# A change to a kernel

A Trainium2 kernel in raw Bass. Each change is traced through the code before it is run; then its result is given, and at the end why.

## The inputs

From the reference program:

~~~python
kernel_name = 'mk_adaln_ffn_d4_seqx_r4_4dc4d3'
~~~

The reference program's inputs, by name, type and shape:

~~~text
x: float32 [32, 64, 1024]
cond_512: float32 [32, 128]
L0_cond_weights: float32 [4, 64, 64, 3]
L0_cond_biases: float32 [4, 64]
L0_cond_mod_w: float32 [4, 64, 128]
L0_cond_mod_b: float32 [4, 64]
L0_ffn_weight: float32 [1024, 1024]
L0_ffn_bias: float32 [1024]
L1_cond_weights: float32 [4, 64, 64, 3]
L1_cond_biases: float32 [4, 64]
L1_cond_mod_w: float32 [4, 64, 128]
L1_cond_mod_b: float32 [4, 64]
L1_ffn_base_w: float32 [1024, 1024]
L1_ffn_base_b: float32 [1024]
L1_ffn_A: float32 [64, 1024]
L1_ffn_B: float32 [16, 1024, 64]
L1_ffn_router_w: float32 [16, 1024]
L2_cond_weights: float32 [4, 64, 64, 3]
L2_cond_biases: float32 [4, 64]
L2_cond_mod_w: float32 [4, 64, 128]
L2_cond_mod_b: float32 [4, 64]
L2_ffn_W_base: float32 [1024, 1024]
L2_ffn_b_base: float32 [1024]
L2_ffn_W_router: float32 [8, 1024]
L2_ffn_b_router: float32 [8]
L2_ffn_lora_A: float32 [8, 1024, 16]
L2_ffn_lora_B: float32 [8, 16, 1024]
L3_cond_weights: float32 [4, 64, 64, 3]
L3_cond_biases: float32 [4, 64]
L3_cond_mod_w: float32 [4, 64, 128]
L3_cond_mod_b: float32 [4, 64]
L3_ffn_U1: float32 [1024, 256]
L3_ffn_V1: float32 [256, 5504]
L3_ffn_U2: float32 [2752, 256]
L3_ffn_V2: float32 [256, 1024]
L3_ffn_b1: float32 [5504]
L3_ffn_b2: float32 [1024]
~~~

## The kernel

This version passes the check below. Parts that the changes do not touch are left out, as marked.

~~~python
import itertools
from contextlib import ExitStack
import numpy as np
import concourse.bass as bass
from concourse import mybir
F32 = mybir.dt.float32
F32R = mybir.dt.float32r
BF16 = mybir.dt.bfloat16
I32 = mybir.dt.int32
U32 = mybir.dt.uint32
ALU = mybir.AluOpType
ACT = mybir.ActivationFunctionType
AX_X = mybir.AxisListType.X
AX_XY = mybir.AxisListType.XY
RED = bass.bass_isa.ReduceOp
DEPTH = 4
P = 128
B = 32
C = 64
L = 1024
NP = B // 2
KB = L // P
HALF = 512
STYLE = 128
NCONV = 4
TAPS = 3
# ... lines 27 to 45 left out
        self.sem, self.n = sem, 0
# ... lines 47 to 56 left out
def by_planes(t):
    return t.rearrange("p (m s) -> p s m", s=2)
def in_planes(t):
    return t.rearrange("p (s m) -> p s m", s=2)
# ... lines 61 to 64 left out
    for ahead in (2, 1, 0):
# ... lines 66 to 70 left out
def take_edges(g, XE, p, row, one):
    planes = in_planes(row)
    carry_over(g, XE[:, bass.ds(p, 1), 0, 2:XW].rearrange("p a (m s) -> p (a s) m", s=2), planes[:, :, 0:4],
               one)
    return carry_over(g, XE[:, bass.ds(p, 1), 2, 0:XW - 2].rearrange("p a (m s) -> p (a s) m", s=2),
                      planes[:, :, HALF - 4:HALF], one)
class Constants:
    def __init__(self, tile):
        self.XE = tile("XE", [P, NP, 3, XW])
        self.ones = tile("ones", [P, 1])
        self.ident = tile("ident", [P, P])
# ... lines 82 to 88 left out
        self.c_part = [tile("c_hi", [P, CW], F32R), tile("c_lo", [P, CW], F32R)]
        self.xin = tile("xin", [P, 2, HALF])
        self.c_raw = tile("c_raw", [P, CW])
# ... lines 92 to 102 left out
def program(nc, d, xs):
    with ExitStack() as root:
        sems = {}
        def sem(name):
            if name not in sems:
                sems[name] = root.enter_context(nc.semaphore(name))
            return sems[name]
        steps = {n: Steps(sem("steps_" + n)) for n in ("dve", "pool", "act")}
        ps = root.enter_context(nc.psum_tensor("ps", [P, 8, HALF], F32))
        K = Constants(lambda name, shape, dt=F32: root.enter_context(nc.sbuf_tensor(name, shape, dt)))
        packs = packed(xs[4])
        nbuf = 0
        for layer in range(DEPTH):
            with ExitStack() as keep:
                kept = {}
                def keep_sb(name, shape, dt):
                    kept[name] = keep.enter_context(nc.sbuf_tensor(f"{name}_{layer}", shape, dt))
                if layer == 0:
                    keep_sb("H_all", [P, NP, L], F32)
                    keep_sb("wq", [P, KB, L], BF16)
                    keep_sb("hmax", [P, NP], F32)
# ... lines 124 to 129 stand in the diff
                    keep_sb("res", [P, NP, R1], F32)
                    keep_sb("b_raw", [P, AHEAD, L], F32)
                if layer == 3:
                    keep_sb("pt_hi", [P, 2, B * C], F32R)
                    keep_sb("pt_lo", [P, 2, B * C], F32R)
                    keep_sb("v1", [P, 2, 2, 2, P], F32)
                    keep_sb("v1_hi", [P, 2, 2, 2, P], F32R)
                    keep_sb("v1_lo", [P, 2, 2, 2, P], F32R)
                    keep_sb("u2", [P, 2, RANK], F32)
                    keep_sb("u2_hi", [P, 2, RANK], F32R)
                    keep_sb("u2_lo", [P, 2, RANK], F32R)
                    keep_sb("b1", [P, 2, 2 * NIB], F32)
                    keep_sb("v2", [P, 2, L], F32)
                    keep_sb("v2_hi", [P, 2, L], F32R)
# ... lines 144 to 153 stand in the diff
                    nbuf += 1
                if layer == 3:
                    gated_ffn(nc, d, xs[nbuf], xs[nbuf + 1], kept, sem, steps, ps)
                    nbuf += 1
def prepare(nc, d, x_src, packs, K, kept, sem, steps, ps):
    with ExitStack() as ctx:
        def sb(name, shape, dt=F32):
            return ctx.enter_context(nc.sbuf_tensor("p_" + name, shape, dt))
        style = sb("style", [P, B])
        mod_w = sb("mod_w", [P, DEPTH, NCONV, 2, C])
        mod_b = sb("mod_b", [P, DEPTH, NCONV])
        wT = sb("wT", [P, DEPTH, NCONV, TAPS, C])
        w1n = sb("w1n", [P, DEPTH, TAPS, C])
        sq = sb("sq", [C, DEPTH, NCONV, TAPS, C])
        wsq = sb("wsq", [C, DEPTH, NCONV, 2, C])
        S = sb("S", [P, DEPTH, NCONV, B])
        S2 = sb("S2", [P, DEPTH, NCONV, B])
        var = sb("var", [P, DEPTH, NCONV, B])
# ... lines 172 to 182 stand in the diff
            sem("p_" + s) for s in (
                "style_loaded", "wt_loaded", "rest_loaded", "style_ps", "demod_in", "demod_ps", "var_ready", "std_ready",
                "zeros_ready", "sq_ready", "c3_ready", "c3t_ps", "act_built", "dve_built", "pool_built",
                "packed_away"))
        hi0_ready = sem("p_hi0_ready")
        xnat_loaded, xpl_ready, x_loaded = sem("l0_xnat_loaded"), sem("l0_xpl_ready"), sem("l0_x_loaded")
        n_style, n_wt, n_rest = 16 * (2 + 3 * DEPTH), 16 * 2 * DEPTH, 16 * 4 * DEPTH
# ... lines 190 to 194 left out
        def _(sp):
            sp.dma_start(style[:, :], d["style"]).then_inc(style_loaded, 16)
            for l in range(DEPTH):
                w = d[f"c{l}_mod_w"].rearrange("s (i c) -> s i c", i=NCONV)
                sp.dma_start(mod_w[:, l, :, :, :],
                             w.unsqueeze(2).broadcast_to([P, NCONV, 2, C])).then_inc(style_loaded, 16)
                for rows in (lo, hi):
                    sp.dma_start(mod_b[rows, l, :], d[f"c{l}_mod_b"]).then_inc(style_loaded, 16)
            sp.dma_start(K.ident[:, :], d["ident"]).then_inc(style_loaded, 16)
            sp.dma_start(kept["xnat"][:, :], x_src[0:P, :]).then_inc(xnat_loaded, 16)
            for l in range(DEPTH):
                for rows in (lo, hi):
                    sp.dma_start(K.cbias[rows, l, :], d[f"c{l}_bias"]).then_inc(rest_loaded, 16)
            rows = x_src.rearrange("(n p) l -> p n l", p=P)
            sp.wait_ge(zeros_ready, 1)
            sp.dma_start(K.XE[:, :, 0, 2:XW], rows[:, :, 0:XW - 2]).then_inc(sem("l0_xe_loaded"), 16)
            sp.dma_start(K.XE[:, :, 2, 0:XW - 2], rows[:, :, L - XW + 2:L]).then_inc(sem("l0_xe_loaded"), 16)
            sp.wait_ge(xpl_ready, 1)
            for s in range(2):
# ... lines 214 to 219 stand in the diff
            for l in range(1, DEPTH):
                sp.dma_start(packs[l - 1], c_full[:, l, :]).then_inc(packed_away, 16)
        @block.tensor
        def _(pe):
            pe.wait_ge(style_loaded, n_style)
            for l in range(DEPTH):
# ... lines 226 to 231 left out
            for l in range(DEPTH):
# ... lines 233 to 246 left out
        def _(act):
# ... lines 248 to 287 left out
            nc.scalar.activation(K.c_part[0][:, :], c_full[:, 0, :], ACT.Copy).then_inc(hi0_ready, 1)
        @block.vector
        def _(dve):
            def step(ins):
                steps["dve"](dve, ins)
# ... lines 293 to 364 left out
        def _(pool):
            def step(ins):
                steps["pool"](pool, ins)
# ... lines 368 to 373 left out
            carry_over(g, kept["xpl"][:, :, :], by_planes(kept["xnat"][:, :]), K.ones[:, :]).then_inc(xpl_ready, 1)
# ... lines 375 to 379 left out
            step(g.tensor_scalar(down[:, 0, :, :, :], wT[:, :, 3, :, :], 0.125, 1.0, ALU.mult, ALU.mult))
            step(g.tensor_scalar(down[:, 1, :, :, :], wT[:, :, 3, :, :], 0.375, 1.0, ALU.mult, ALU.mult))
            one, three = down[:, 0], down[:, 1]
            e = [sec(C4, t, lo, 0, C) for t in range(TAPS)]
            o = [sec(C4, t, hi, 0, C) for t in range(TAPS)]
# ... lines 385 to 391 left out
            copy(o[2], one[hi, :, 2, :])
            for t in range(TAPS):
                copy(sec(C4, t + 1, both, C, P), sec(C4, t, both, 0, C))
# ... lines 395 to 400 stand in the diff
    r0 = g0 - NP
    lay = f"l{layer}_"
    with_ffn = layer in (1, 2)
    with ExitStack() as ctx:
        def sb(name, shape, dt=F32):
            return ctx.enter_context(nc.sbuf_tensor(lay + name, shape, dt))
        def sb2(name, shape):
            return [sb(name + "_hi", shape, F32R), sb(name + "_lo", shape, F32R)]
        XE, ones, ident, c_part, c_raw, xin, Z = K.XE, K.ones, K.ident, K.c_part, K.c_raw, K.xin, K.Z[:, layer]
# ... lines 410 to 412 left out
        EY = sb("EY", [P, 3, 2, B])
        Xs = sb2("x", [P, 2, HALF + 2])
        Us = sb2("u", [P, 2, HALF + 4])
        Zs = sb2("z", [P, 2, TAPS, C])
        As = [sb("a_hi", [P, 2, 6 * C], F32R), sb("a_lo", [P, 2, 4 * C], F32R)]
# ... lines 418 to 424 stand in the diff
            qv = sb("qv", [P, HALF])
            qm = sb("qm", [P, HALF])
        else:
            stage = kept["b_raw"] if layer == 1 else sb("stage", [P, SLOTS, KB * SMALL[2] if layer == 2 else L])
        if with_ffn:
            carrier = sb("carrier", [P, 3])
            bias = sb("bias", [P, L])
# ... lines 432 to 460 left out
        with ExitStack() as early:
# ... lines 462 to 473 left out
            bias_n = sb_early("bias_n", [P, L]) if with_ffn else None
# ... lines 475 to 480 left out
        if with_ffn:
            xr = sb("xr", [P, L])
# ... lines 483 to 514 left out
        zeros_ready, chi_ready, clo_ready = sem("zeros_ready"), sem("chi_ready"), sem("clo_ready")
# ... lines 516 to 526 left out
        c_loaded = sem("c_loaded")
# ... lines 528 to 534 left out
        if layer == 0:
            half_loaded, xnat_loaded, xpl_ready, xe_loaded = (sem(lay + s) for s in (
# ... lines 537 to 543 left out
        if with_ffn:
            bias_loaded, small_read, ffn_done, xr_loaded, xr_biased, xo_ready, x_stored = (sem(s) for s in (
# ... lines 546 to 550 left out
        def _(sp):
            def load_next(p, free):
                sp.wait_ge(xl_ready, free)
                load_planes(sp, xin, x_loaded, x_src, p)
            def load_natural(p):
                if not (isinstance(p, int) and p == 0):
                    sp.wait_ge(xpl_ready, p)
                sp.dma_start(xnat[:, :], x_src[bass.ds(p * P, P), :]).then_inc(xnat_loaded, 16)
            def spread(p, free):
                sp.wait_ge(xpl_ready, p + 1)
                if free is not None:
                    sp.wait_ge(xl_ready, free)
                for s in range(2):
# ... lines 564 to 569 stand in the diff
                sp.dma_start(staged(k), chunks[k][0]).then_inc(chunk_loaded[k % SLOTS], 16)
            def load_pack():
                sp.dma_start(c_raw[:, :], pack).then_inc(c_loaded, 16)
            def load_residual(p):
                sp.dma_start(xr[:, :], x_src[bass.ds(p * P, P), :]).then_inc(xr_loaded, 16)
            def store(p):
                sp.wait_ge(xo_ready, r0 + p + 1)
                sp.dma_start(x_dst[bass.ds(p * P, P), :], xr[:, :]).then_inc(x_stored, 16)
            if with_ffn:
                sp.dma_start(bias_n[:, :], d[f"ffn{layer}_bias"].partition_broadcast(P)).then_inc(bias_loaded, 16)
            if layer == 1:
                sp.dma_start(iota[:, :], d["count16"].partition_broadcast(P)).then_inc(side[4], 16)
            if layer == 2:
                sp.dma_start(rank[:, :], d["count8"].partition_broadcast(P)).then_inc(side[4], 16)
                sp.dma_start(router_bias[:, :], d["ffn2_router_bias"].partition_broadcast(P)).then_inc(side[4], 16)
            for k in range(min(2, len(chunks))):
                load_chunk(k)
            if layer == 0:
                def load_blocks(a, b):
                    for k in range(a, b):
# ... lines 590 to 595 stand in the diff
                load_natural(2)
                load_blocks(1, AHEAD_W)
                spread(2, 4)
# ... lines 599 to 606 left out
            if with_ffn:
                sp.wait_ge(clo_ready, layer)
                load_pack()
                sp.wait_ge(c_loaded, 16 * (layer + 1))
                sp.wait_ge(ey_ready, n)
                load_residual(0)
            def iteration(p, first, ahead):
                if layer == 0:
                    if not first:
                        sp.wait_ge(side[2], p)
                    sp.dma_start(stage[:, :],
                                 d["ffn0_w_halves"][bass.ds(p * P, P), :]).then_inc(half_loaded, 16)
                if with_ffn and not first:
                    store(p - 1)
                if ahead > 1 and layer == 0 and not first:
                    spread(p + 2, 2 * (g0 + p) + 4)
                    if ahead > 2:
# ... lines 624 to 629 stand in the diff
                        sp.wait_ge(xe_taken, p)
                    load_residual(p)
            if layer == 3:
                for i in range(2):
                    load_gated(sp, d, kept, sem(f"f_w_loaded{i}"), i, i, P)
                sp.dma_start(kept["b1"][:, :, :],
                             d["ffn3_b1"].rearrange("p (g n) -> p g n", g=2)).then_inc(sem("f_const_loaded"), 16)
# ... lines 637 to 642 stand in the diff
                for k in range(AHEAD):
                    sp.dma_start(kept["b_raw"][:, k, :],
                                 d["ffn1_b"][k * P:(k + 1) * P, :]).then_inc(sem("e_b_ahead"), 16)
            if layer == 2:
                sp.wait_ge(xl_ready, 2 * (g0 + NP))
                load_planes(sp, xin, x_loaded, x_dst, 0)
# ... lines 649 to 652 left out
        def _(pe):
# ... lines 654 to 729 left out
            def weights_g(p):
                pe.wait_ge(al_ready, 2 * (g0 + p) + 2)
                if with_ffn and not (isinstance(p, int) and p < 2):
                    pe.wait_ge(xo_ready, r0 + p - 1)
# ... lines 734 to 875 left out
        def _(act):
# ... lines 877 to 898 left out
            def cross_g(p):
                act.wait_ge(g_done, 2 * (g0 + p) + 2)
                wait_pos(act, gl_ready, g0 + p)
                nc.scalar.activation(g_f[0:C, :, C:HALF], ps[C:P, 5:7, 0:TAPS7], ACT.Copy).then_inc(g_crossed, 1)
                nc.scalar.activation(g_f[C:P, :, 0:TAPS7], ps[0:C, 5:7, C:HALF], ACT.Copy).then_inc(g_crossed, 1)
            def split_g(p):
                act.wait_ge(g_summed, g0 + p + 1)
                nc.scalar.activation(Gs[0][:, :, :], g_f[:, :, :], ACT.Copy).then_inc(gh_ready, 1)
            def read_h(p, h):
                act.wait_ge(m_done, 2 * (g0 + p) + h + 1)
                nc.scalar.activation(hs[:, h, :], ps[:, 3 + h, :], ACT.Identity,
                                     bias=EY[:, 1, 0, bass.ds(h * NP + p, 1)],
                                     scale=dem3e[:, bass.ds(h * NP + p, 1)]).then_inc(hs_ready, 1)
            def split_h(p):
# ... lines 913 to 917 left out
                nc.scalar.activation(dst.rearrange("p k (h c) -> p h k c", h=2),
                                     ps[:, 3:5, :].rearrange("p h (k c) -> p h k c", c=C),
                                     ACT.Copy).then_inc(hh_ready, 1)
            def chunk(k):
                act.wait_ge(chunk_loaded[k % SLOTS], 16 * loads_of(k))
                nc.scalar.activation(chunks[k][1][0], staged(k), ACT.Copy).then_inc(chunk_hi, 1)
            def tail(p):
# ... lines 925 to 928 left out
                if layer == 2:
                    act.wait_ge(side[1], side0[1] + p + 1)
                    nc.scalar.activation(gsp[0][:, :], ps[:, 7, 3 * P:4 * P], ACT.Copy).then_inc(side[2], 1)
                if layer == 3:
                    act.wait_ge(small_done, r0 + p + 1)
                    nc.scalar.activation(pr[:, :], ps[:, 7, 0:RANK], ACT.Copy).then_inc(side[0], 1)
            def tail_p(p):
                act.wait_ge(side[1], side0[1] + p + 1)
                nc.scalar.activation(kept["pt_hi"][:, :, bass.ds(p * P, P)],
                                     ps[:, 7, 2 * P:4 * P].rearrange("p (r t) -> p r t", r=2),
                                     ACT.Copy).then_inc(side[2], 1)
            def next_weights():
                act.wait_ge(c_loaded, 16 * (layer + 1))
                act.wait_ge(c0_done, 2 * (g0 + NP))
                nc.scalar.activation(c_part[0][:, :], c_raw[:, :], ACT.Copy).then_inc(chi_ready, 1)
# ... lines 944 to 958 left out
            def quantise(i):
                act.wait_ge(half_loaded, 16 * (i + 1))
                act.wait_ge(side[3], i + 1)
                nc.scalar.activation(qv[:, :], stage[:, :], ACT.Copy, scale=wr[:, :]).then_inc(side[2], 1)
# ... lines 963 to 987 left out
            def iteration(p, first, ahead):
                if first:
                    first_pair()
                    return
# ... lines 992 to 997 stand in the diff
                    quantise(p - 1)
                read_h(p, 0)
                if ahead:
# ... lines 1001 to 1004 left out
                if ahead:
# ... lines 1006 to 1009 left out
                if ahead:
# ... lines 1011 to 1020 left out
            if layer == 3:
                act.wait_ge(sem("f_w_loaded0"), 48)
                nc.scalar.activation(kept["v1_hi"][:, 0, :, :, :].rearrange("p r g i -> p (r g) i"),
                                     kept["v1"][:, 0, :, :, :].rearrange("p r g i -> p (r g) i"),
                                     ACT.Copy).then_inc(sem("f_w_hi"), 1)
                nc.scalar.activation(kept["u2_hi"][:, 0, :], kept["u2"][:, 0, :], ACT.Copy).then_inc(sem("f_w_hi"), 1)
                tail_p(NP - 1)
        @block.vector
        def _(dve):
            def step(ins):
                steps["dve"](dve, ins)
# ... lines 1032 to 1035 left out
            def split_x(p):
                for h in range(2):
                    dve.wait_ge(xh_ready, 2 * (g0 + p) + h + 1)
                    v.scalar_tensor_tensor(Xs[1][:, h, 1:HALF + 1], xin[:, h, :], column(s_x, p, h),
                                           Xs[0][:, h, 1:HALF + 1].bitcast(F32), ALU.mult,
                                           ALU.subtract).then_inc(xl_ready, 1)
            def split_z(p):
                for h in range(2):
                    dve.wait_ge(zh_ready, 2 * (g0 + p) + h + 1)
                    v.scalar_tensor_tensor(Zs[1][:, h, :, :].rearrange("p k c -> p (k c)"),
                                           Z[:, :, :].rearrange("p k c -> p (k c)"), column(s_v, p, h),
                                           Zs[0][:, h, :, :].rearrange("p k c -> p (k c)").bitcast(F32), ALU.mult,
                                           ALU.subtract).then_inc(zl_ready, 1)
            def read_a(p):
                dve.wait_ge(ah_ready, 2 * (g0 + p) + 2)
                for h in range(2):
                    v.scalar_tensor_tensor(As[1][:, h, :], ps[:, 2, h * 4 * C:(h + 1) * 4 * C], column(s_p, p, h),
                                           As[0][:, h, C:5 * C].bitcast(F32), ALU.mult, ALU.subtract).then_inc(al_ready, 1)
            def read_u(p, h):
                dve.wait_ge(uh_ready, 2 * (g0 + p) + h + 1)
                v.scalar_tensor_tensor(Us[1][:, h, 1:HALF + 1], ps[:, h, :], column(s_u, p, h),
                                       Us[0][:, h, 1:HALF + 1].bitcast(F32), ALU.mult,
                                       ALU.subtract).then_inc(ul_ready, 1)
# ... lines 1059 to 1061 left out
            def split_g(p):
                dve.wait_ge(gh_ready, g0 + p + 1)
                v.tensor_tensor(Gs[1][:, :, :], g_f[:, :, :], Gs[0][:, :, :].bitcast(F32),
                                ALU.subtract).then_inc(gl_ready, 1)
            def split_h(p):
                dve.wait_ge(hh_ready, g0 + p + 1)
                if layer > 0:
                    parts = [hsp[i][:, :, :].rearrange("p k (h c) -> p k h c", h=2) for i in range(2)]
                    v.tensor_tensor(parts[1], ps[:, 3:5, :].rearrange("p h (k c) -> p k h c", c=C),
                                    parts[0].bitcast(F32), ALU.subtract).then_inc(hl_ready, 1)
# ... lines 1072 to 1075 left out
            def next_weights():
                dve.wait_ge(chi_ready, layer + 1)
                v.tensor_tensor(c_part[1][:, :], c_raw[:, :], c_part[0][:, :].bitcast(F32),
                                ALU.subtract).then_inc(clo_ready, 1)
            todo = iter(range(POOL_CHUNKS, len(chunks)))
            def some_chunks(count):
                for k in itertools.islice(todo, count):
                    dve.wait_ge(chunk_hi, ch0 + k + 1)
                    v.tensor_tensor(chunks[k][1][1], staged(k), chunks[k][1][0].bitcast(F32),
                                    ALU.subtract).then_inc(lo_by_dve, 1)
# ... lines 1086 to 1154 left out
            def tail(p):
# ... lines 1156 to 1187 left out
                if layer == 2:
# ... lines 1189 to 1215 left out
                    v.tensor_tensor(gsp[1][:, :], ps[:, 7, 3 * P:4 * P], gsp[0][:, :].bitcast(F32),
                                    ALU.subtract).then_inc(side[3], 1)
                    dve.wait_ge(side[3], side0[3] + p + 1)
                    v.tensor_copy(tau[:, 0:1], tau[:, 0:1]).then_inc(small_read, 1)
                if with_ffn:
                    dve.wait_ge(ffn_done, r0 + p + 1)
                    dve.wait_ge(xr_biased, r0 + p + 1)
                    x2 = xr[:, :].rearrange("p (s c m) -> p s c m", s=2, c=2)
                    v.tensor_tensor(x2, ps[:, 5:7, :].rearrange("p c (m s) -> p s c m", s=2), x2, ALU.add).then_inc(xo_ready, 1)
            def tail_p(p):
                dve.wait_ge(side[2], side0[2] + p + 1)
                cols = bass.ds(p * P, P)
                v.tensor_tensor(kept["pt_lo"][:, :, cols],
                                ps[:, 7, 2 * P:4 * P].rearrange("p (r t) -> p r t", r=2),
                                kept["pt_hi"][:, :, cols].bitcast(F32), ALU.subtract).then_inc(side[3], 1)
# ... lines 1231 to 1235 left out
            def quantise(i):
# ... lines 1237 to 1246 left out
                v.tensor_tensor(dst.rearrange("p a m -> p (a m)"), qv[:, :], qm[:, :],
                                ALU.subtract).then_inc(side[3], 1)
            def first_pair():
# ... lines 1250 to 1261 left out
                if layer == 0:
                    dve.wait_ge(side[0], KB)
                    v.tensor_reduce(qm[:, 0:1], wamax[:, :], AX_X, ALU.max).then_inc(side[4], 1)
# ... lines 1265 to 1278 left out
            def iteration(p, first, ahead):
# ... lines 1280 to 1282 left out
                if ahead:
                    read_a(p + 1)
                    split_x(p + 1)
                if ahead > 1:
# ... lines 1287 to 1292 stand in the diff
                        split_g(p + 1)
                if layer == 3:
                    tail_p(p - 1)
                if ahead:
                    read_u(p + 1, 0)
                split_h(p)
                if ahead:
# ... lines 1300 to 1302 left out
                elif with_ffn:
                    next_weights()
# ... lines 1305 to 1309 left out
            if layer == 3:
                dve.wait_ge(sem("f_w_hi"), 1)
                v.tensor_tensor(kept["v1_lo"][:, 0, :, :, :].rearrange("p r g i -> p (r g) i"),
                                kept["v1"][:, 0, :, :, :].rearrange("p r g i -> p (r g) i"),
                                kept["v1_hi"][:, 0, :, :, :].rearrange("p r g i -> p (r g) i").bitcast(F32),
                                ALU.subtract).then_inc(sem("f_w_lo"), 1)
                dve.wait_ge(sem("f_w_hi"), 2)
                v.tensor_tensor(kept["u2_lo"][:, 0, :], kept["u2"][:, 0, :], kept["u2_hi"][:, 0, :].bitcast(F32),
                                ALU.subtract).then_inc(sem("f_w_lo"), 1)
                tail_p(NP - 1)
        @block.gpsimd
        def _(pool):
            def step(ins):
                steps["pool"](pool, ins)
# ... lines 1324 to 1330 left out
            for t in Us:
                step(g.memset(t[:, :, 0:1].bitcast(F32), 0.0))
                last = g.memset(t[:, :, HALF + 1:HALF + 4].bitcast(F32), 0.0)
# ... lines 1334 to 1339 left out
            step(g.memset(ve_f[:, :, :], 0.0))
            g.memset(EY[:, :, :, :], 0.0).then_inc(zeros_ready, 1)
            if layer == 0:
# ... lines 1343 to 1350 stand in the diff
                g.tensor_tensor(chunks[k][1][1], staged(k), chunks[k][1][0].bitcast(F32),
                                ALU.subtract).then_inc(lo_by_pool, 1)
            if with_ffn:
                pool.wait_ge(bias_loaded, 16 * n)
                step(g.tensor_copy(in_planes(bias[:, :]), by_planes(bias_n[:, :])))
            for k in range(min(POOL_CHUNKS, len(chunks))):
                chunk(k)
            pool.wait_ge(ey_ready, n)
            def patch(p):
                for h in range(2):
                    pool.wait_ge(hs_ready, 2 * (g0 + p) + h + 1)
                    carry_over(g, hs[:, h, :].rearrange("p (a b) -> p a b", b=2)[:, 0:HALF // 2:HALF // 2 - 1, :],
                               EY[:, 0:3:2, :, bass.ds(h * NP + p, 1)].rearrange("p s m a -> p s (m a)"),
                               ones[:, :]).then_inc(hs_patched, 1)
            def iteration(p, first, ahead):
# ... lines 1366 to 1371 stand in the diff
                if layer == 2:
# ... lines 1373 to 1379 stand in the diff
            return ctx.enter_context(nc.sbuf_tensor("q_" + name, shape, dt))
        amax = sb("amax", [P, 2])
        inv = sb("inv", [P, 3])
# ... lines 1383 to 1398 stand in the diff
        def turns(eng, body):
            body(0, 0, True)
            body(1, 1, True)
            with eng.Fori(1, NP // 2) as j:
                for s in range(2):
# ... lines 1404 to 1412 stand in the diff
            load(0, 0)
            load(1, 1)
            with sp.Fori(0, NP // 2 - 1) as j:
# ... lines 1416 to 1419 left out
            load_planes(sp, K.xin, sem("x_loaded"), x_dst, 0)
            store(NP - 2, 0)
            store(NP - 1, 1)
            for s in range(2):
# ... lines 1424 to 1450 stand in the diff
                    act.wait_ge(quant_ready, p - 1)
                nc.scalar.activation(value[:, s, :].unsqueeze(1), H_all[:, bass.ds(p, 1), :], ACT.Copy,
                                     scale=inv[:, 1:2]).then_inc(value_ready, 1)
            turns(act, body)
        @block.vector
# ... lines 1456 to 1465 stand in the diff
            dve.wait_ge(inv_ready, 1)
            def quantise(p, s, first):
                dve.wait_ge(value_ready, p + 1)
                v.tensor_scalar(magic[:, s, :].bitcast(I32), value[:, s, :].bitcast(I32), 0x7F800000, None,
                                ALU.bitwise_and).then_inc(mask_ready, 1)
                dve.wait_ge(mask_ready, p + 1)
                v.tensor_scalar(magic[:, s, :], magic[:, s, :], 2.0 ** -6, 1.5 * 2 ** 20, ALU.max,
                                ALU.mult).then_inc(magic_ready, 1)
                dve.wait_ge(magic_ready, p + 1)
                v.tensor_tensor(value[:, s, :], value[:, s, :], magic[:, s, :], ALU.add).then_inc(sum_ready, 1)
                dve.wait_ge(sum_ready, p + 1)
                if not first:
                    dve.wait_ge(mm_done, p - 1)
                v.tensor_tensor(quant[:, s, :, :].rearrange("p k t -> p (k t)"), value[:, s, :],
# ... lines 1480 to 1492 stand in the diff
            finish(0, 0, True)
            quantise(2, 0, False)
            finish(1, 1, True)
            with dve.Fori(1, NP // 2 - 1) as j:
# ... lines 1497 to 1500 left out
            quantise(NP - 1, 1, False)
            finish(NP - 2, 0, False)
# ... lines 1503 to 1508 stand in the diff
                    pe.wait_ge(xo_ready, p - 1)
                for k in range(KB):
                    for o in range(2):
                        mm = nc.tensor.matmul(ps[:, 2 * s + o, :], quant[:, s, k, :],
                                              wq[:, k, o * HALF:(o + 1) * HALF],
                                              start=(k == 0), stop=(k == KB - 1))
                mm.then_inc(mm_done, 1)
            turns(pe, body)
def expert_delta(nc, d, x_src, x_dst, K, kept, sem, steps, ps):
    comb, res = kept["comb"], kept["res"]
    with ExitStack() as ctx:
        def sb(name, shape, dt=F32):
            return ctx.enter_context(nc.sbuf_tensor("e_" + name, shape, dt))
        ident = K.ident
# ... lines 1523 to 1526 left out
        xr = sb("xr", [P, 2, L])
        xo = sb("xo", [P, 2, L])
        b_dram = d["ffn1_b"].rearrange("(k p) o -> k p o", p=P)
        (b_hi, b_lo, g_ready, t_done, gh_ready, gl_ready, mm_done, xo_ready, edges_taken) = (
            sem("e_" + s) for s in ("b_hi", "b_lo", "g_ready", "t_done", "gh_ready", "gl_ready",
                                    "mm_done", "xo_ready", "edges_taken"))
        loaded, xr_loaded, stored = ([sem(f"e_{n}{s}") for s in range(2)] for n in (
# ... lines 1534 to 1538 left out
        def _(sp):
            def load(p, s):
                sp.dma_start(xr[:, s, :], x_src[bass.ds(p * P, P), :]).then_inc(xr_loaded[s], 16)
            def store(p, s):
                sp.wait_ge(xo_ready, p + 1)
                sp.dma_start(x_dst[bass.ds(p * P, P), :], xo[:, s, :]).then_inc(stored[s], 16)
# ... lines 1545 to 1553 left out
            load_planes(sp, K.xin, sem("x_loaded"), x_dst, 0)
# ... lines 1555 to 1559 left out
        def _(pe):
# ... lines 1561 to 1569 left out
            def product(p, s, first):
                pe.wait_ge(gl_ready, p + 1)
                if not first:
                    pe.wait_ge(xo_ready, p - 1)
# ... lines 1574 to 1680 left out
def gated_ffn(nc, d, x_src, x_dst, kept, sem, steps, ps):
    pt = [kept["pt_hi"], kept["pt_lo"]]
    T = B * C // 2
    NT = T // P
    with ExitStack() as ctx:
        def sb(name, shape, dt=F32):
            return ctx.enter_context(nc.sbuf_tensor("f_" + name, shape, dt))
        v1, u2, b1, v2 = (kept[n] for n in ("v1", "u2", "b1", "v2"))
        v1sp, u2sp, v2sp = ([kept[n + "_hi"], kept[n + "_lo"]] for n in ("v1", "u2", "v2"))
        bias_n = sb("bias_n", [P, L])
        bias = sb("bias", [P, L])
# ... lines 1692 to 1695 left out
        xr = sb("xr", [P, NT, L])
        xo = sb("xo", [P, 2, L])
# ... lines 1698 to 1705 left out
        xr_loaded = [sem(f"f_xr_loaded{k}") for k in range(NT // 2)]
# ... lines 1707 to 1742 left out
        def _(pe):
            for half in range(2):
# ... lines 1745 to 1774 left out
                def body(i, n, s, first, short):
                    for g in range(2):
                        gate_up(n, s, g, short)
                        if not first:
                            project(i - 1, n - 1, 1 - s, g, False)
# ... lines 1780 to 1799 left out
        def _(act):
# ... lines 1801 to 1813 left out
            def silu(i, n, g, m):
                act.wait_ge(gu_done, 2 * n + g + 1)
                nc.scalar.activation(gate[0:m, g, :], ps[0:m, 2 * g, :], ACT.Silu,
                                     bias=b1[0:m, 0, bass.ds(2 * i + g, 1)]).then_inc(silu_ready, 1)
# ... lines 1818 to 1824 left out
            for half in range(2):
                def body(i, n, s, first, short):
                    m = rows_of(short)
                    next_short = isinstance(i, int) and i == NIB - 2
                    silu(i, n, 0, m)
                    if not short:
                        split_v1(n + 1, 1 - s, next_short)
                    act_hi(n, 0, m)
                    silu(i, n, 1, m)
                    act_hi(n, 1, m)
                    if not short:
                        split_u2(n + 1, 1 - s, next_short)
# ... lines 1837 to 1847 left out
        def _(dve):
# ... lines 1849 to 1870 left out
            for half in range(2):
                def body(i, n, s, first, short):
                    m = rows_of(short)
                    next_short = isinstance(i, int) and i == NIB - 2
                    multiply(i, n, 0, m)
                    if not short:
                        split_v1(n + 1, 1 - s, next_short)
                    multiply(i, n, 1, m)
                    if not short:
                        split_u2(n + 1, 1 - s, next_short)
# ... lines 1881 to 1900 left out
        def _(pool):
# ... lines 1902 to 1904 left out
            for half in range(2):
                def body(i, n, s, first, short):
                    m = rows_of(short)
                    for g in range(2):
                        pool.wait_ge(ah_ready, 2 * n + g + 1)
                        nc.gpsimd.tensor_tensor(asp[1][0:m, g, :], prod[0:m, g, :],
                                                asp[0][0:m, g, :].bitcast(F32),
                                                ALU.subtract).then_inc(al_ready, 1)
# ... lines 1913 to 1952 left out
def kernel(**inputs):
# ... lines 1954 to 1961 left out
    xs = [d["x"]]
    for i in range(n_buf - 1):
        xs.append(nc.dram_tensor(f"x_{i + 1}", (B * C, L), F32, kind="Internal").ap())
    xs.append(nc.dram_tensor("out", (B * C, L), F32, kind="ExternalOutput").ap())
# ... lines 1966 to 1968 left out
~~~

## The check

Each version is built for the chip and then run in the instruction-level simulator with its race detector on. The run must end, and the outputs must be finite and agree with the reference within bounds. A version can fail by a data race, a semaphore race, a deadlock, NaN or inf, wrong values, a read of memory that it has not written, or a refusal by the build. The simulator fills memory that was never written with NaN and refuses most reads of bytes that still belong to an earlier tile. The race detector takes semaphore waits and drains, with what follows from them, as order. Queue order serves between TensorE's matmuls and transposes, except in the row-tile case below; on another engine it does not order a compute instruction's write after an earlier compute instruction's read, whatever the distance. It also counts as data races, when nothing orders them, two engines on one PSUM bank and 32-partition quadrant, reads included; two matmuls from different row tiles of one tiling mode into one bank and quadrant; and two Pool instructions in which different Q7 cores both read or both write the same 16 partitions, the cores being counted from each operand's start partition. A wait on an engine's compute instruction covers its earlier compute instructions. Most reads of SBUF or PSUM bytes last written under another tensor's name are refused, padding included.

## Change 1, to the kernel above

~~~diff
--- before.py
+++ after.py
@@ -124,6 +124,8 @@
                     keep_sb("w_inv", [P, 1], F32)
                     keep_sb("xnat", [P, L], F32)
                     keep_sb("xpl", [P, 2, HALF], F32)
+                    keep_sb("bias", [P, 2, HALF], F32)
+                    keep_sb("xb", [P, 2, HALF], F32)
                     prepare(nc, d, xs[0], packs, K, kept, sem, steps, ps)
                 if layer == 1:
                     keep_sb("comb", [P, NP, E1], F32)
@@ -144,10 +146,10 @@
                     keep_sb("v2_lo", [P, 2, L], F32R)
                 writes_x = layer in (1, 2)
                 pack = packs[layer] if layer < 3 else None
-                conv_phase(nc, layer, d, xs[nbuf], xs[nbuf + 1] if writes_x else None, pack, K, kept, sem, steps, ps)
+                conv_phase(nc, layer, d, xs[nbuf], xs[nbuf + 1] if writes_x or layer == 0 else None, pack, K, kept, sem, steps, ps)
                 nbuf += writes_x
                 if layer == 0:
-                    fp8_ffn(nc, d, xs[nbuf], xs[nbuf + 1], K, kept, sem, steps, ps)
+                    fp8_ffn(nc, xs[nbuf + 1], K, kept, sem, steps, ps)
                     nbuf += 1
                 if layer == 1:
                     expert_delta(nc, d, xs[nbuf], xs[nbuf + 1], K, kept, sem, steps, ps)
@@ -172,11 +174,10 @@
         std = sb("std", [P, DEPTH, NCONV, B])
         dem = sb("dem", [P, DEPTH, NCONV, B])
         tmp = sb("tmp", [P, DEPTH, NCONV, B])
-        upn = sb("upn", [P, 2, DEPTH, TAPS, C])
-        upt = sb("upt", [P, 2, DEPTH, TAPS, C])
-        down = sb("down", [P, 2, DEPTH, TAPS, C])
         mark = sb("mark", [P, 1])
         H_flat = kept["H_all"][:, :, :].rearrange("p n l -> p (n l)")
+        upn, upt, down = (H_flat[:, i * 2 * DEPTH * TAPS * C:(i + 1) * 2 * DEPTH * TAPS * C].rearrange(
+            "p (f l k c) -> p f l k c", f=2, l=DEPTH, k=TAPS) for i in range(3))
         c_full = H_flat[:, NP * L - DEPTH * CW:NP * L].rearrange("p (l c) -> p l c", l=DEPTH)
         (style_loaded, wt_loaded, rest_loaded, style_ps, demod_in, demod_ps, var_ready, std_ready, zeros_ready, sq_ready,
          c3_ready, c3t_ps, act_built, dve_built, pool_built, packed_away) = (
@@ -214,6 +215,8 @@
                 for h in range(2):
                     sp.dma_start(K.xin[s * C:s * C + C, h, :],
                                  kept["xpl"][h * C:h * C + C, s, :]).then_inc(x_loaded, 16)
+            sp.dma_start(kept["xb"][:, :, :].rearrange("p s m -> p (s m)"),
+                         d["ffn0_bias"].partition_broadcast(P)).then_inc(sem("l0_bias_loaded"), 16)
             sp.wait_ge(act_built, 1)
             sp.wait_ge(dve_built, 1)
             sp.wait_ge(pool_built, 1)
@@ -395,6 +398,12 @@
             for t in range(TAPS - 1):
                 copy(K.Z[:, :, TAPS - 1 - t, :], sec(C4, t, both, 0, C))
             g.tensor_copy(K.Z[:, :, 0, :], sec(C4, TAPS - 1, both, 0, C)).then_inc(pool_built, 1)
+            pool.wait_ge(sem("l0_bias_loaded"), 16)
+            step(g.tensor_copy(kept["bias"][:, :, :],
+                               by_planes(kept["xb"][:, :, :].rearrange("p s m -> p (s m)"))))
+            pool.wait_ge(xpl_ready, 1)
+            g.tensor_tensor(kept["xb"][:, :, :], kept["xpl"][:, :, :], kept["bias"][:, :, :],
+                            ALU.add).then_inc(sem("l0_xb_ready"), 1)
 def conv_phase(nc, layer, d, x_src, x_dst, pack, K, kept, sem, steps, ps):
     g0 = NP * layer
     n = layer + 1
@@ -418,7 +427,8 @@
         Gs = sb2("g", [P, 2, HALF])
         g_f = sb("g_f", [P, 2, HALF])
         if layer == 0:
-            xnat, xpl = kept["xnat"], kept["xpl"]
+            xnat, xpl, xb = kept["xnat"], kept["xpl"], kept["xb"]
+            xb_ready, xb_stored = sem("l0_xb_ready"), sem("l0_xb_stored")
             stage = sb("stage", [P, HALF])
             wamax = sb("wamax", [P, KB])
             wr = sb("wr", [P, 1])
@@ -564,6 +574,10 @@
                     for h in range(2):
                         sp.dma_start(xin[s * C:s * C + C, h, :],
                                      xpl[h * C:h * C + C, s, :]).then_inc(x_loaded, 16)
+            def store_biased(p):
+                sp.wait_ge(xb_ready, p + 1)
+                sp.dma_start(x_dst[bass.ds(p * P, P), :],
+                             xb[:, :, :].rearrange("p s m -> p (s m)")).then_inc(xb_stored, 16)
             def load_chunk(k):
                 if k >= SLOTS:
                     wait_lo(sp, k - SLOTS)
@@ -590,6 +604,7 @@
                         if k >= AHEAD_W:
                             sp.wait_ge(side[0], k - AHEAD_W + 1)
                         sp.dma_start(whole_block(k), w0_dram[k]).then_inc(block_loaded[k % AHEAD_W], 16)
+                store_biased(0)
                 load_natural(1)
                 load_blocks(0, 1)
                 spread(1, 2)
@@ -624,6 +639,8 @@
                         load_natural(p + 3)
                 elif ahead > 1 and layer > 0:
                     load_next(p + 2, 2 * (g0 + p) + 4)
+                if layer == 0 and ahead:
+                    store_biased(p + 1)
                 if with_ffn and not first:
                     sp.wait_ge(x_stored, 16 * (r0 + p))
                     if layer == 2:
@@ -637,6 +654,8 @@
                 sp.dma_start(kept["v2"][:, :, :],
                              d["ffn3_v2"].rearrange("(r p) o -> p r o", p=P)).then_inc(sem("f_const_loaded"), 16)
             over_pairs(sp, iteration)
+            if layer == 0:
+                sp.wait_ge(xb_stored, 16 * NP)
             if layer == 1:
                 for k in range(len(chunks) - SLOTS, len(chunks)):
                     wait_lo(sp, k)
@@ -992,6 +1011,8 @@
                 if ahead:
                     read_a(p + 1)
                     split_x(p + 1)
+                elif layer == 0:
+                    next_weights()
                 if ahead > 1:
                     split_z(p + 2)
                 if layer == 0:
@@ -1287,6 +1308,8 @@
                     split_z(p + 2)
                 if layer == 0:
                     quantise(p - 1)
+                    if not ahead:
+                        next_weights()
                 if ahead:
                     sum_g(p + 1)
                     if layer == 0:
@@ -1343,8 +1366,14 @@
                 def planes(p):
                     pool.wait_ge(xnat_loaded, 16 * (p + 1))
                     wait_pos(pool, x_loaded, x_dmas * p)
+                    pool.wait_ge(xb_ready, p)
                     carry_over(g, xpl[:, :, :], by_planes(xnat[:, :]), ones[:, :]).then_inc(xpl_ready, 1)
+                def biased(p):
+                    pool.wait_ge(xpl_ready, p + 1)
+                    pool.wait_ge(xb_stored, 16 * p)
+                    g.tensor_tensor(xb[:, :, :], xpl[:, :, :], kept["bias"][:, :, :], ALU.add).then_inc(xb_ready, 1)
                 planes(1)
+                biased(1)
                 planes(2)
             def chunk(k):
                 pool.wait_ge(chunk_hi, ch0 + k + 1)
@@ -1366,6 +1395,8 @@
                 if layer == 0 and ahead > 1 and not first:
                     planes(p + 2)
                 patch(p)
+                if layer == 0 and ahead > 1:
+                    biased(p + 2)
                 if with_ffn:
                     pool.wait_ge(xr_loaded, 16 * (r0 + p + 1))
                     g.tensor_tensor(xr[:, :], xr[:, :], bias[:, :], ALU.add).then_inc(xr_biased, 1)
@@ -1373,7 +1404,7 @@
                     pool.wait_ge(xo_ready, r0 + p + 1)
                     take_edges(g, XE, p, xr[:, :], ones[:, :]).then_inc(xe_taken, 1)
             over_pairs(pool, iteration)
-def fp8_ffn(nc, d, x_src, x_dst, K, kept, sem, steps, ps):
+def fp8_ffn(nc, x_dst, K, kept, sem, steps, ps):
     H_all, wq, hmax, w_inv = (kept[n] for n in ("H_all", "wq", "hmax", "w_inv"))
     with ExitStack() as ctx:
         def sb(name, shape, dt=F32):
@@ -1383,16 +1414,13 @@
         value = sb("value", [P, 2, L])
         magic = sb("magic", [P, 2, L])
         quant = sb("quant", [P, 2, KB, P], BF16)
-        bias_n = sb("bias_n", [P, L])
-        bias = sb("bias", [P, L])
         xr = sb("xr", [P, 2, L])
-        xb = sb("xb", [P, 2, L])
         xo = sb("xo", [P, 2, L])
-        names = ("bias_loaded", "amax_part", "amax_all", "inv_ready", "value_ready", "mask_ready", "magic_ready",
+        names = ("amax_part", "amax_all", "inv_ready", "value_ready", "mask_ready", "magic_ready",
                  "sum_ready", "quant_ready", "q_mm_done", "q_xo_ready")
-        (bias_loaded, amax_part, amax_all, inv_ready, value_ready, mask_ready, magic_ready, sum_ready,
+        (amax_part, amax_all, inv_ready, value_ready, mask_ready, magic_ready, sum_ready,
          quant_ready, mm_done, xo_ready) = (sem(s) for s in names)
-        xr_biased, bias_ready, edges_taken = sem("q_xr_biased"), sem("q_bias_ready"), sem("q_edges_taken")
+        edges_taken = sem("q_edges_taken")
         xr_loaded = [sem(f"q_xr_loaded{s}") for s in range(2)]
         stored = [sem(f"q_stored{s}") for s in range(2)]
         block = ctx.enter_context(nc.Block())
@@ -1404,9 +1432,8 @@
                     body(2 * j + s, s, False)
         @block.sync
         def _(sp):
-            sp.dma_start(bias_n[:, :], d["ffn0_bias"].partition_broadcast(P)).then_inc(bias_loaded, 16)
             def load(p, s):
-                sp.dma_start(xr[:, s, :], x_src[bass.ds(p * P, P), :]).then_inc(xr_loaded[s], 16)
+                sp.dma_start(xr[:, s, :], x_dst[bass.ds(p * P, P), :]).then_inc(xr_loaded[s], 16)
             def store(p, s):
                 sp.wait_ge(xo_ready, p + 1)
                 sp.dma_start(x_dst[bass.ds(p * P, P), :], xo[:, s, :]).then_inc(stored[s], 16)
@@ -1424,27 +1451,12 @@
                 sp.wait_ge(stored[s], 8 * NP)
         @block.gpsimd
         def _(pool):
-            pool.wait_ge(amax_part, 1)
-            nc.gpsimd.partition_all_reduce(amax[:, 1:2], amax[:, 0:1], P, RED.max).then_inc(amax_all, 1)
-            pool.wait_ge(bias_loaded, 16)
-            nc.gpsimd.tensor_copy(in_planes(bias[:, :]), by_planes(bias_n[:, :])).then_inc(bias_ready, 1)
-            pool.wait_ge(bias_ready, 1)
-            def take(p, s):
-                pool.wait_ge(xo_ready, p + 1)
-                take_edges(nc.gpsimd, K.XE, p, xo[:, s, :], K.ones[:, :]).then_inc(edges_taken, 1)
-            def body(p, s, first):
-                if not first:
-                    take(p - 2, s)
-                pool.wait_ge(xr_loaded[s], 8 * (p - s) + 16)
-                nc.gpsimd.tensor_tensor(in_planes(xb[:, s, :]), by_planes(xr[:, s, :]), in_planes(bias[:, :]),
-                                        ALU.add).then_inc(xr_biased, 1)
-            turns(pool, body)
-            take(NP - 2, 0)
-            take(NP - 1, 1)
+            with pool.Fori(0, NP // 2) as j:
+                for s in range(2):
+                    pool.wait_ge(xo_ready, 2 * j + s + 1)
+                    take_edges(nc.gpsimd, K.XE, 2 * j + s, xo[:, s, :], K.ones[:, :]).then_inc(edges_taken, 1)
         @block.scalar
         def _(act):
-            act.wait_ge(sem("c_loaded"), 16)
-            nc.scalar.activation(K.c_part[0][:, :], K.c_raw[:, :], ACT.Copy).then_inc(sem("chi_ready"), 1)
             act.wait_ge(inv_ready, 1)
             def body(p, s, first):
                 if not first:
@@ -1456,10 +1468,8 @@
         def _(dve):
             v = nc.vector
             v.tensor_reduce(amax[:, 0:1], hmax[:, :], AX_X, ALU.max).then_inc(amax_part, 1)
-            dve.wait_ge(sem("chi_ready"), 1)
-            v.tensor_tensor(K.c_part[1][:, :], K.c_raw[:, :], K.c_part[0][:, :].bitcast(F32),
-                            ALU.subtract).then_inc(sem("clo_ready"), 1)
             dve.wait_ge(amax_all, 1)
+            steps["dve"](dve, v.tensor_reduce(amax[:, 1:2], ps[:, 7, 0:P], AX_X, ALU.max))
             steps["dve"](dve, v.tensor_scalar(inv[:, 0:1], amax[:, 1:2], 1e-12, 1.0 / FP8_MAX, ALU.max, ALU.mult))
             steps["dve"](dve, v.reciprocal(inv[:, 1:2], inv[:, 0:1]))
             v.tensor_tensor(inv[:, 2:3], inv[:, 0:1], w_inv[:, :], ALU.mult).then_inc(inv_ready, 1)
@@ -1480,13 +1490,13 @@
                                 magic[:, s, :], ALU.subtract).then_inc(quant_ready, 1)
             def finish(p, s, first):
                 dve.wait_ge(mm_done, p + 1)
-                dve.wait_ge(xr_biased, p + 1)
+                dve.wait_ge(xr_loaded[s], 8 * (p - s) + 16)
                 if not first:
                     dve.wait_ge(stored[s], 8 * (p - s))
                     dve.wait_ge(edges_taken, p - 1)
                 v.scalar_tensor_tensor(xo[:, s, :].rearrange("p (t c m) -> p t c m", t=2, c=2),
                                        ps[:, 2 * s:2 * s + 2, :].rearrange("p c (m t) -> p t c m", t=2),
-                                       inv[:, 2:3], xb[:, s, :].rearrange("p (t c m) -> p t c m", t=2, c=2),
+                                       inv[:, 2:3], xr[:, s, :].rearrange("p (t c m) -> p t c m", t=2, c=2),
                                        ALU.mult, ALU.add).then_inc(xo_ready, 1)
             quantise(0, 0, True)
             quantise(1, 1, True)
@@ -1503,6 +1513,9 @@
             finish(NP - 1, 1, False)
         @block.tensor
         def _(pe):
+            pe.wait_ge(amax_part, 1)
+            nc.tensor.transpose(ps[:, 7, 0:P], amax[:, 0:1].broadcast_to([P, P]),
+                                K.ident[:, :]).then_inc(amax_all, 1)
             def body(p, s, first):
                 pe.wait_ge(quant_ready, p + 1)
                 if not first:
~~~

### Trace

Step 1, the hunks.
- `keep_sb` adds `bias` and `xb`, [P, 2, HALF] each, to layer 0.
- `conv_phase` layer 0 gets `xs[1]` as `x_dst`; `fp8_ffn` loses `d` and `x_src`.
- `upn`, `upt`, `down` become views at the start of `H_flat`.
- Prepare SP: loads `ffn0_bias` into `xb`, incrementing `l0_bias_loaded`.
- Prepare Pool: builds `bias` in plane order, then `xb` for pair 0, incrementing `l0_xb_ready`.
- Conv SP: `store_biased`, `xb_stored`, a final wait for 16 * NP.
- Conv ACT and DVE: `next_weights` in the last layer 0 iteration.
- Conv Pool: `planes` waits on `xb_ready`; `biased` is new.
- `fp8_ffn`: bias buffers, their DMA, `bias_loaded`, `bias_ready`, `xr_biased` and the weight split are removed; `amax` crosses partitions through a PE transpose into bank 7; Pool only takes edges; `finish` reads `xr`.

Step 2, prepare views. Each view has 2*4*3*64 = 1536 floats, so the three end at 4608 of 16384. `c_full` begins at 16384 - 4*CW, so the views are disjoint if CW <= 2944. The value of CW is left out. All of it is written and read under the name of `H_all`, so the rename adds no foreign-name read. The layer 0 total cannot be formed from printed lines.

Step 3, pair 0 of `xb`. Can Pool overwrite the raw bias while still reading it? The copy to `bias` is wrapped in `step`, the waiting form used throughout, and it first waits for `l0_bias_loaded` at 16. The add then waits for `xpl_ready` at 1. The result has even columns in plane 0 and odd in plane 1, for x and bias alike. `l0_xb_ready` becomes 1.

Step 4, the `xb` and `xpl` handshake. SP `store_biased(0)` waits for 1 and brings `xb_stored` to 16. Pool `planes(1)` waits for `xb_ready` 1, so the pair 0 add has read `xpl`. `biased(1)` waits for `xpl_ready` 2 and `xb_stored` 16, then makes `xb_ready` 2. `planes(2)` waits for 2.
At p = 0, SP stores pair 1 and Pool `biased(2)` waits for 32. At p = 7, `planes(9)` waits for `xb_ready` 9, given by `biased(8)` in trip 6; `biased(9)` waits for 144, whose last part is `store_biased(8)` in SP trip 7. That store waits for `xb_ready` 9, already given. SP's preceding `spread(9, 18)` needs `xpl_ready` 10 from `planes(9)`, ahead of `biased(9)` on Pool. No cycle appears. Pool ends with `biased(15)` at p = 13, SP with `store_biased(15)` at p = 14, giving 256 = 16 * NP. Only one store is in flight at a time, so the multiples of 16 are unambiguous.

Step 5, the early `next_weights`. ACT waits for `c_loaded` 16 and `c0_done` 32 before replacing `c_part[0]`; DVE waits for `chi_ready` 1 before writing `c_part[1]`. The pack load for layer 0 and the PE lines behind `c0_done` are left out. `fp8_ffn` never received `pack`, so its old `c_loaded` wait must have been fed by `conv_phase`. Counts of `chi_ready` and `clo_ready` remain one for each of layers 0 to 2.

Step 6, the transpose. PE waits for `amax_part`, and reads a column broadcast along the free axis with an fp32 identity. Output element [i, j] is amax[j], so the DVE maximum over 128 columns gives the global maximum on every partition. The DVE read waits for `amax_all` 1; the other PE outputs in this block use banks 0 to 3. As the Trainium skill's PSUM page states, TensorE may write there and VectorE may read there, and the wait keeps them from colliding in the bank.

Step 7, the new residual read. `finish(0, 0)` waits for `xr_loaded[0]` 16, `finish(2, 0)` for 32. `xr` now holds biased planes, the layout the old `xb` had. Row p is loaded from `x_dst` before its store, because `finish(p)` lies between load and `xo_ready`. The loop lines 1416 to 1419 that reload `xr` are left out. Pool's new loop waits for 1 to 16 and increments `edges_taken` once each, which meets `finish`'s p - 1.

Step 8, waits that go with the removed increments. `xr_biased` and `bias_ready` were local `q_` names. Was `bias_loaded` local too? The old tuple built it by `(sem(s) for s in names)` with the bare string `"bias_loaded"`. The program's `sem(name)` hands back one semaphore per name for the whole run. In `conv_phase`, `bias_loaded, small_read, ... = (sem(s) for s in (` also uses bare names, without `lay`; the strings themselves are left out.

Step 9, counting it. Pool in a `with_ffn` layer waits `pool.wait_ge(bias_loaded, 16 * n)` with `n = layer + 1`. Layer 1 therefore asks for 32. The printed increment in that layer is a single `d[f"ffn{layer}_bias"]` DMA, which gives 16; layer 0 is not `with_ffn` and gives none. Before the change the other 16 came from the deleted `ffn0_bias` DMA in `fp8_ffn`, which resolves how the passing code reached 32. The replacement DMA increments `l0_bias_loaded`, a different name, and n is unchanged. In layer 1 the count stays at 16 while Pool waits for 32.

Step 10, what stops. Pool never copies `bias`, never reaches its pair loop, and so gives no `hs_patched` or `xr_biased`. DVE `tail` waits on `xr_biased` before `xo_ready`, and SP `store` waits on `xo_ready`. No later printed increment of `bias_loaded` can run, since layer 2 lies behind this block.

Step 11, weighing. The layer 0 handshake, transpose and residual order hold on the printed lines. The missing 16 counts at layer 1 are met on every schedule, before any value is compared. The remaining doubt is the hidden string list and possible build limits in layer 0. The forecast is a hang in layer 1 at Pool's wait on `bias_loaded`.

Verdict before the run: it deadlocks (chance of passing: 6 in 100).

### Result

The version deadlocked.

~~~text
DeadlockException: Deadlock detected!
simulate(): machine quiescent with 36 timeline(s) still parked — deadlock:
  core 0 I-1972: parked on SemWait { wait: SyncWait { sync_type: semaphore, id: 198, ant_name: Some("lo_by_pool"), wait_mode: sem_ge_imm, wait_value: Some(1), wait_reg: None }, receive_overhead_ns: 0 }
  core 0 I-2230: parked on SemWait { wait: SyncWait { sync_type: semaphore, id: 156, ant_name: Some("hs_patched"), wait_mode: sem_ge_imm, wait_value: Some(33), wait_reg: None }, receive_overhead_ns: 29 }
  core 0 I-2936: parked on SemWait { wait: SyncWait { sync_type: semaphore, id: 188, ant_name: Some("chunk_loaded0"), wait_mode: sem_ge_imm, wait_value: Some(32), wait_reg: None }, receive_overhead_ns: 8 }
[cut]
~~~

## Trying a fix

Steps 8 to 10 found this fault. Pool, held short of 32 on `bias_loaded`, never reaches `chunk(0)`, so `lo_by_pool` misses 1; `hs_patched` 33 is 2 * 16 + 1, layer 1's first patch. The message is cut before any `bias_loaded` line. The moved DMA and its wait need that name.

~~~diff
--- before.py
+++ after.py
@@ -217,5 +217,5 @@
                                  kept["xpl"][h * C:h * C + C, s, :]).then_inc(x_loaded, 16)
             sp.dma_start(kept["xb"][:, :, :].rearrange("p s m -> p (s m)"),
-                         d["ffn0_bias"].partition_broadcast(P)).then_inc(sem("l0_bias_loaded"), 16)
+                         d["ffn0_bias"].partition_broadcast(P)).then_inc(sem("bias_loaded"), 16)
             sp.wait_ge(act_built, 1)
             sp.wait_ge(dve_built, 1)
@@ -399,5 +399,5 @@
                 copy(K.Z[:, :, TAPS - 1 - t, :], sec(C4, t, both, 0, C))
             g.tensor_copy(K.Z[:, :, 0, :], sec(C4, TAPS - 1, both, 0, C)).then_inc(pool_built, 1)
-            pool.wait_ge(sem("l0_bias_loaded"), 16)
+            pool.wait_ge(sem("bias_loaded"), 16)
             step(g.tensor_copy(kept["bias"][:, :, :],
                                by_planes(kept["xb"][:, :, :].rearrange("p s m -> p (s m)"))))
~~~

The layer 0 DMA again gives `bias_loaded` its first 16, so layers 1 and 2 reach 32 and 48. The prepare wait counts exactly 16, and the next increment comes in a later block, after it. No buffer grows and one semaphore name goes. The remaining risk is a race or wrong value after layer 1 that the hang hid, such as in the left-out reload of `xr`; the printed orders make that unlikely. Chance of passing: 87 in 100.

The patched version passed the check.

The run confirms that both layers' waits on `bias_loaded` are met and that no later fault appears in the simulator; the patched version was not run on a chip. It cures the fault: the missing count is supplied by a real load, no wait is added, and nothing of the change is given up. The two renamed lines were tested only together. The threshold of the layer 1 and 2 wait was another place to mend.

## Why change 1 failed

The code's `sem(name)` keeps one counter per name for the whole program, and a wait takes an absolute count. `16 * n` therefore includes a load made in layer 0, before any `with_ffn` layer. In the passing kernel the `ffn0_bias` DMA in `fp8_ffn` supplied it under the same bare name.

A chip would hang too (not run): the Trainium skill's page on debugging hangs lists unsatisfiable semaphore waits as a cause.

The trace in hindsight. The forecast of the trace was right, and step 9 decided it. Step 10 named `hs_patched` but did not list `lo_by_pool`, which Pool's missed chunks hold back earlier.

Steps 2, 5, 7 and 8 rested partly on left-out lines: CW, the pack load and `c0_done`, the `xr` reload, and the semaphore strings. Step 3 relied on the unseen body of `Steps`. The patched version keeps the `xb` handshake, the `H_all` views, the early `next_weights` and the transpose, and it passes, which settles those doubts for the check. It also bears out that the conv phase shares the bare `bias_loaded` name.

To carry over. When an increment is removed or moved to another semaphore, find every later wait on the old name whose absolute threshold counted that increment, such as `16 * n` in another layer, and recount it against the increments that remain.
